# Thinning of cross-engine waits around the expert FFN, the layer-norm statistics and the output store, with an initial credit on the store semaphore

A Trainium2 kernel in raw Bass, reviewed for correctness before it was run.

## The reference

~~~python
import numpy as np
import jax
import jax.numpy as jnp
def _softmax(x, axis=-1):
    return jax.nn.softmax(x, axis=axis)
def _gelu(x):
    return jax.nn.gelu(x, approximate=True)
def _silu(x):
    return jax.nn.silu(x)
def _sigmoid(x):
    return jax.nn.sigmoid(x)
def _layernorm(x, axis=-1, eps=1e-05):
    m = jnp.mean(x, axis=axis, keepdims=True)
    v = jnp.var(x, axis=axis, keepdims=True)
    return (x - m) / jnp.sqrt(v + eps)
def _scatter_add(tgt, idx, src, axis=0):
    return tgt.at[idx].add(src)
def _segment_sum(src, seg, n):
    return jax.ops.segment_sum(src, seg, n)
kernel_name = 'mk_flamingo_gated_d1_seqx_r8_1fc653'
def setup_inputs(seed: int=0):
    np.random.seed(seed)
    _w = jnp.asarray
    def _rec_inputs():
        import jax
        import jax.numpy as jnp
        _rk = jax.random.key(seed)
        x = -0.0002928 + 1 * jax.random.normal(jax.random.fold_in(_rk, 1), (8, 256, 128), jnp.float32)
        _lenS = 256 - jax.random.randint(jax.random.fold_in(_rk, 7), (8,), 0, max(1, 256 // 4) + 1, jnp.int32)
        _lenS2 = 256 - jax.random.randint(jax.random.fold_in(_rk, 8), (8,), 0, max(1, 256 // 4) + 1, jnp.int32)
        _ctx_512P = jax.random.normal(jax.random.fold_in(_rk, 11), (8, 16, 64), jnp.float32)
        _ctx_512c = jax.random.dirichlet(jax.random.fold_in(_rk, 511), 0.3 * jnp.ones((16,), jnp.float32), (8, 256))
        _ctx_512t = jnp.einsum('bsk,bkd->bsd', _ctx_512c, _ctx_512P)
        _ctx_512t = _ctx_512t * jax.lax.rsqrt(jnp.mean(jnp.square(_ctx_512t)) + 1e-12) * 0.953939
        ctx_512 = 0.00222621 + 0.99962 * (_ctx_512t + 0.3 * jax.random.normal(jax.random.fold_in(_rk, 611), (8, 256, 64), jnp.float32))
        _g = jax.random.normal(jax.random.fold_in(_rk, 9001), (2, 1), jnp.float32)
        _g = jnp.sign(_g) * jnp.maximum(jnp.abs(_g), 1.0) + (_g == 0) * 1.0
        g_xattn = _g[0]
        g_ffn = _g[1]
        return (x, ctx_512, g_xattn, g_ffn)
    x, ctx_512, g_xattn, g_ffn = _rec_inputs()
    def _L0_xattn_setup():
        import jax, jax.numpy as jnp
        import numpy as np
        B, T, TC, C, CC, H = (2, 256, 64, 128, 64, 16)
        D = C // H
        def _heads(t):
            b, l, _ = t.shape
            return t.reshape(b, l, H, D).transpose(0, 2, 1, 3)
        key = jax.random.key(seed)
        ks = jax.random.split(key, 18)
        w = lambda k, i, o: jax.random.normal(k, (i, o), jnp.float32) / np.sqrt(i).astype(np.float32)
        return {'x': jax.random.normal(ks[0], (B, T, C), jnp.float32), 'cross_input': jax.random.normal(ks[1], (B, TC, CC), jnp.float32), 'Wk': w(ks[2], C, C), 'bk': jnp.zeros((C,), jnp.float32), 'Wq': w(ks[3], C, C), 'bq': jnp.zeros((C,), jnp.float32), 'Wv': w(ks[4], C, C), 'bv': jnp.zeros((C,), jnp.float32), 'Wck': w(ks[5], CC, C), 'bck': jnp.zeros((C,), jnp.float32), 'Wcq': w(ks[6], C, C), 'bcq': jnp.zeros((C,), jnp.float32), 'Wcv': w(ks[7], CC, C), 'bcv': jnp.zeros((C,), jnp.float32), 'Wp': w(ks[8], C, C), 'bp': jnp.zeros((C,), jnp.float32)}
    _L0_xattn_all = _L0_xattn_setup()
    _L0_xattn_in = {k: v for k, v in _L0_xattn_all.items() if k in ('Wk', 'bk', 'Wq', 'bq', 'Wv', 'bv', 'Wck', 'bck', 'Wcq', 'bcq', 'Wcv', 'bcv', 'Wp', 'bp')}
    del _L0_xattn_all
    def _L0_ffn_setup():
        import jax, jax.numpy as jnp
        import numpy as np
        from jax import lax
        TOP_K = 4
        N_GROUP = 4
        TOPK_GROUP = 2
        ROUTED_SCALE = 2.5
        NEG_INF = -1000000000.0
        def _route(xf, router_weight, router_bias):
            T = xf.shape[0]
            E = router_weight.shape[0]
            logits = xf @ router_weight.T
            scores = jax.nn.sigmoid(logits)
            s_choice = scores + router_bias
            per_group = E // N_GROUP
            sg = s_choice.reshape(T, N_GROUP, per_group)
            group_scores = lax.top_k(sg, 2)[0].sum(-1)
            _, gidx = lax.top_k(group_scores, TOPK_GROUP)
            gmask = jnp.zeros((T, N_GROUP), dtype=bool).at[jnp.arange(T)[:, None], gidx].set(True)
            masked = jnp.where(gmask[:, :, None], sg, NEG_INF).reshape(T, E)
            _, topk_idx = lax.top_k(masked, TOP_K)
            w = jnp.take_along_axis(scores, topk_idx, axis=1)
            w = w / (w.sum(-1, keepdims=True) + 1e-20) * ROUTED_SCALE
            combine = jnp.zeros((T, E), dtype=xf.dtype).at[jnp.arange(T)[:, None], topk_idx].add(w)
            return combine
        key = jax.random.key(seed)
        ks = jax.random.split(key, 6)
        B, S, H, I, E = (2, 256, 128, 64, 16)
        x = jax.random.normal(ks[0], (B, S, H), dtype=jnp.float32)
        router_weight = jax.random.normal(ks[1], (E, H), dtype=jnp.float32) * 0.02
        router_bias = jnp.zeros((E,), dtype=jnp.float32)
        w_gate = jax.random.normal(ks[2], (E, I, H), dtype=jnp.float32) * 0.02
        w_up = jax.random.normal(ks[3], (E, I, H), dtype=jnp.float32) * 0.02
        w_down = jax.random.normal(ks[4], (E, H, I), dtype=jnp.float32) * 0.02
        return {'x': x, 'router_weight': router_weight, 'router_bias': router_bias, 'w_gate': w_gate, 'w_up': w_up, 'w_down': w_down}
    _L0_ffn_all = _L0_ffn_setup()
    _L0_ffn_in = {k: v for k, v in _L0_ffn_all.items() if k in ('router_weight', 'router_bias', 'w_gate', 'w_up', 'w_down')}
    del _L0_ffn_all
    return {'x': x, 'ctx_512': ctx_512, 'g_xattn': g_xattn, 'g_ffn': g_ffn, 'L0_xattn_Wk': _L0_xattn_in['Wk'], 'L0_xattn_bk': _L0_xattn_in['bk'], 'L0_xattn_Wq': _L0_xattn_in['Wq'], 'L0_xattn_bq': _L0_xattn_in['bq'], 'L0_xattn_Wv': _L0_xattn_in['Wv'], 'L0_xattn_bv': _L0_xattn_in['bv'], 'L0_xattn_Wck': _L0_xattn_in['Wck'], 'L0_xattn_bck': _L0_xattn_in['bck'], 'L0_xattn_Wcq': _L0_xattn_in['Wcq'], 'L0_xattn_bcq': _L0_xattn_in['bcq'], 'L0_xattn_Wcv': _L0_xattn_in['Wcv'], 'L0_xattn_bcv': _L0_xattn_in['bcv'], 'L0_xattn_Wp': _L0_xattn_in['Wp'], 'L0_xattn_bp': _L0_xattn_in['bp'], 'L0_ffn_router_weight': _L0_ffn_in['router_weight'], 'L0_ffn_router_bias': _L0_ffn_in['router_bias'], 'L0_ffn_w_gate': _L0_ffn_in['w_gate'], 'L0_ffn_w_up': _L0_ffn_in['w_up'], 'L0_ffn_w_down': _L0_ffn_in['w_down']}
def reference(x, ctx_512, g_xattn, g_ffn, L0_xattn_Wk, L0_xattn_bk, L0_xattn_Wq, L0_xattn_bq, L0_xattn_Wv, L0_xattn_bv, L0_xattn_Wck, L0_xattn_bck, L0_xattn_Wcq, L0_xattn_bcq, L0_xattn_Wcv, L0_xattn_bcv, L0_xattn_Wp, L0_xattn_bp, L0_ffn_router_weight, L0_ffn_router_bias, L0_ffn_w_gate, L0_ffn_w_up, L0_ffn_w_down):
    import jax
    import jax.numpy as jnp
    def _L0_xattn_ref(x, cross_input, Wk, bk, Wq, bq, Wv, bv, Wck, bck, Wcq, bcq, Wcv, bcv, Wp, bp):
        import jax, jax.numpy as jnp
        import numpy as np
        B, T, TC, C, CC, H = (2, 256, 64, 128, 64, 16)
        D = C // H
        def _heads(t):
            b, l, _ = t.shape
            return t.reshape(b, l, H, D).transpose(0, 2, 1, 3)
        scale = np.float32(1.0 / np.sqrt(D))
        q = _heads(x @ Wq + bq)
        k = _heads(x @ Wk + bk)
        v = _heads(x @ Wv + bv)
        att = jnp.einsum('bhqd,bhkd->bhqk', q, k) * scale
        causal = jnp.tril(jnp.ones((T, T), bool))
        att = jnp.where(causal[None, None], att, -jnp.inf)
        y = jnp.einsum('bhqk,bhkd->bhqd', jax.nn.softmax(att, axis=-1), v)
        qc = _heads(x @ Wcq + bcq)
        kc = _heads(cross_input @ Wck + bck)
        vc = _heads(cross_input @ Wcv + bcv)
        attc = jnp.einsum('bhqd,bhkd->bhqk', qc, kc) * scale
        y = y + jnp.einsum('bhqk,bhkd->bhqd', jax.nn.softmax(attc, axis=-1), vc)
        y = y.transpose(0, 2, 1, 3).reshape(x.shape[0], T, C)
        return y @ Wp + bp
    def _L0_ffn_ref(x, router_weight, router_bias, w_gate, w_up, w_down):
        import jax, jax.numpy as jnp
        import numpy as np
        from jax import lax
        TOP_K = 4
        N_GROUP = 4
        TOPK_GROUP = 2
        ROUTED_SCALE = 2.5
        NEG_INF = -1000000000.0
        def _route(xf, router_weight, router_bias):
            T = xf.shape[0]
            E = router_weight.shape[0]
            logits = xf @ router_weight.T
            scores = jax.nn.sigmoid(logits)
            s_choice = scores + router_bias
            per_group = E // N_GROUP
            sg = s_choice.reshape(T, N_GROUP, per_group)
            group_scores = lax.top_k(sg, 2)[0].sum(-1)
            _, gidx = lax.top_k(group_scores, TOPK_GROUP)
            gmask = jnp.zeros((T, N_GROUP), dtype=bool).at[jnp.arange(T)[:, None], gidx].set(True)
            masked = jnp.where(gmask[:, :, None], sg, NEG_INF).reshape(T, E)
            _, topk_idx = lax.top_k(masked, TOP_K)
            w = jnp.take_along_axis(scores, topk_idx, axis=1)
            w = w / (w.sum(-1, keepdims=True) + 1e-20) * ROUTED_SCALE
            combine = jnp.zeros((T, E), dtype=xf.dtype).at[jnp.arange(T)[:, None], topk_idx].add(w)
            return combine
        B, S, H = x.shape
        E = w_gate.shape[0]
        xf = x.reshape(-1, H)
        combine = _route(xf, router_weight, router_bias)
        out = jnp.zeros_like(xf)
        for e in range(E):
            g = xf @ w_gate[e].T
            u = xf @ w_up[e].T
            y_e = jax.nn.silu(g) * u @ w_down[e].T
            out = out + combine[:, e:e + 1] * y_e
        return out.reshape(B, S, H)
    x = x + jnp.tanh(g_xattn[0]) * _L0_xattn_ref(_layernorm(x, axis=-1), ctx_512, L0_xattn_Wk, L0_xattn_bk, L0_xattn_Wq, L0_xattn_bq, L0_xattn_Wv, L0_xattn_bv, L0_xattn_Wck, L0_xattn_bck, L0_xattn_Wcq, L0_xattn_bcq, L0_xattn_Wcv, L0_xattn_bcv, L0_xattn_Wp, L0_xattn_bp)
    x = x + jnp.tanh(g_ffn[0]) * _L0_ffn_ref(_layernorm(x, axis=-1), L0_ffn_router_weight, L0_ffn_router_bias, L0_ffn_w_gate, L0_ffn_w_up, L0_ffn_w_down)
    return x
_drawn_inputs = setup_inputs
def setup_inputs(seed=0):
    import zlib
    import numpy as np
    out = dict(_drawn_inputs(seed))
    spreads = {'L0_xattn_bk': (0.0, 0.8),
     'L0_xattn_bq': (0.0, 0.563),
     'L0_xattn_bv': (0.0, 0.1),
     'L0_xattn_bck': (0.0, 0.8),
     'L0_xattn_bcq': (0.0, 0.483),
     'L0_xattn_bcv': (0.0, 0.1),
     'L0_xattn_bp': (0.0, 0.1),
     'L0_ffn_router_bias': (0.0, 0.8)}
    factors = {'L0_ffn_router_weight': 8.0,
     'L0_ffn_w_gate': 8.0,
     'L0_ffn_w_up': 8.0,
     'L0_ffn_w_down': 8.0}
    for name, (base, spread) in spreads.items():
        noise = np.random.default_rng([zlib.crc32(name.encode()), seed]).standard_normal(out[name].shape)
        drawn = base * np.exp(spread * noise) if base else spread * noise
        out[name] = jnp.asarray(drawn.astype(out[name].dtype))
    for name, factor in factors.items():
        out[name] = (out[name] * factor).astype(out[name].dtype)
    return out
~~~

## The kernel before

This version passed the check below.

Parts that the change does not touch are left out, as marked.

~~~python
import concourse.bass as bass
from concourse import mybir
from contextlib import ExitStack
FP32 = mybir.dt.float32
BF16 = mybir.dt.bfloat16
ALU = mybir.AluOpType
ACT = mybir.ActivationFunctionType
AX = mybir.AxisListType
B, T, C, CC, H, E, I = 8, 256, 128, 64, 16, 16, 64
D = C // H
NQ = T // 128
SCALE = D ** -0.5
EPS = 1e-5
NEG_INF = -1e9
MASKED = -1e30
PAD = -3e38
TAKEN = -2e38
TOP_GROUPS, TOP_EXPERTS, GROUPS = 2, 4, 4
ROUTED_SCALE = 2.5
PARTS = 3
STACK = PARTS * PARTS * D
SHIFT_ROW = STACK
VW = 32
SUM_COL = D
SELF, CROSS = 0, 1
NB = E * I // 128
# ... lines 27 to 36 left out
LAST_CHUNK = [max(c for c in range(NC2) if S2_GROUP[c] == g) for g in range(8)]
PV_SLOT = [LAST_CHUNK[g] + 2 for g in range(8)]
NP = 7
# ... lines 40 to 44 left out
SLOTS = NC2 + 3
# ... lines 46 to 50 left out
FFN_SLOT = [13, 15, 17, 18, 20, 22, 24, 26]
DOWN_SLOT = [20, 21, 22, 23, 24, 26, 28, 30]
RF = 4
MISC = [("y3", 0, -1), ("xnT", 1, 1), ("yT", 2, -1), ("qproj", 3, 1), ("wp", 4, -1), ("kproj", 5, 1),
        ("vproj", 6, 1), ("xn2T", 8, -1), ("shift_cross", 9, 0), ("route", 10, -1), ("y0", 11, 0), ("combT", 14, -1),
        ("y1", 16, 0), ("y2", 23, 0), ("shift_self", 26, 1)]
NMISC = len(MISC)
FIRST_TICK, LOOP_LO, LOOP_HI, LAST_TICK = -1, 1, 7, B
# ... lines 59 to 70 left out
def build(nc, x, ctxT, w_model, w_ctx, cols, rows, w_pairs, w_down_in, out):
    stack = ExitStack()
    with stack:
        def sb(name, shape, dt=FP32):
            return stack.enter_context(nc.sbuf_tensor(name, shape, dt))
        def sem(name):
            return stack.enter_context(nc.semaphore(name))
# ... lines 78 to 83 left out
        w_gate, w_up = w_pairs_sb[:, 0, :], w_pairs_sb[:, 1, :]
        w_down = sb("w_down", [128, NB, C])
        cols_sb = sb("cols_sb", [C, 6])
        bias_q = sb("bias_q", [C, 2])
# ... lines 88 to 131 left out
        combT = sb("combT", [E, T])
        comb = sb("comb", [128, NB, T])
        f_tanh, f_gate = sb("f_tanh", [128, T]), sb("f_gate", [128, T])
        f_h, f_hc = sb("f_h", [128, RF, T]), sb("f_hc", [128, RF, T])
        y_out = sb("y_out", [128, NQ, C])
        q_scr = nc.dram_tensor("q_scr", (2, PARTS, D, H, 2 * T), BF16).ap()
        k_scr = nc.dram_tensor("k_scr", (2, D, PARTS, H, 2 * T), BF16).ap()
        c_scr = nc.dram_tensor("c_scr", (E, T), FP32).ap()
        bank = [stack.enter_context(nc.psum_tensor(f"bank{n}", [128, 512], FP32)) for n in range(8)]
# ... lines 141 to 151 left out
        stats_done = sem("stats_done")
        rstd_done = sem("rstd_done")
        rstd_step = sem("rstd_step")
        xn_done = sem("xn_done")
# ... lines 156 to 174 left out
        stats2_done = sem("stats2_done")
        rstd2_done = sem("rstd2_done")
        rstd2_step = sem("rstd2_step")
        xn2_done = sem("xn2_done")
# ... lines 179 to 183 left out
        f_tanh_done = sem("f_tanh_done")
        f_gate_done = sem("f_gate_done")
        f_h_done = sem("f_h_done")
        f_hc_done = sem("f_hc_done")
        down_used = sem("down_used")
        out_done = sem("out_done")
        stored = sem("stored")
        pool_carrier, sp_carrier = sem("pool_carrier"), sem("sp_carrier")
        block = stack.enter_context(nc.Block())
# ... lines 193 to 206 left out
        def _(sp):
# ... lines 208 to 217 left out
            def tick(t, par):
                if on(t + 2):
                    ge(sp, x_loaded, (t + 2) * 32)
                    sp.sem_inc(sp_carrier, 1)
                    ge(sp, res_done, t + 1)
                    sp.sem_inc(sp_carrier, 1)
                    if on(t):
                        ge(sp, misc_free, misc_number(t - 1, "vproj") + 1)
                    load_x(t + 2 if isinstance(t, int) else (t + 2) % B, par)
                if on(t):
                    ge(sp, misc_free, misc_number(t, "shift_cross") + 1)
                    sp.dma_start(q_stack[SHIFT_ROW:SHIFT_ROW + 1, par, :, CROSS, :], shiftT[:, CROSS, :]).then_inc(shift_in[CROSS], 16)
                if on(t + 1):
                    b, p1 = t + 1, 1 - par
                    for n in range(PARTS):
                        ge(sp, split_done, b * 6 + n + 1)
                        sp.dma_start(q_scr[p1, n].rearrange("d h x -> h d x"), part[:, 0, n, :]).then_inc(part_stored, 16)
                    ge(sp, pv_done, (b - 1) * 8)
                    sp.sem_inc(sp_carrier, 1)
                    if isinstance(b, int) and b < 2:
                        sp.wait_ge(stack_cleared, 2 * b + 2)
                        sp.dma_start(k_stack[SHIFT_ROW:SHIFT_ROW + 1, p1], ones_row[:, :]).then_inc(ones_in, 16)
                    ge(sp, part_stored, b * 96 + 48)
                    for n in range(PARTS):
                        src = q_scr[p1, n].rearrange("d h x -> d (h x)").unsqueeze(1).broadcast_to([D, PARTS, H * 2 * T])
                        sp.dma_start(q_stack[n * PARTS * D:(n + 1) * PARTS * D, p1], src).then_inc(stack_in, 16)
                    sp.dma_start(q_stack[SHIFT_ROW:SHIFT_ROW + 1, p1], zero_row[:, :]).then_inc(stack_in, 16)
                    for n in range(PARTS):
                        ge(sp, split_done, b * 6 + PARTS + n + 1)
                        sp.dma_start(k_scr[p1, :, n].rearrange("d h x -> h d x"), part[:, 1, n, :]).then_inc(part_stored, 16)
                    ge(sp, part_stored, b * 96 + 96)
                    for n in range(PARTS):
                        src = k_scr[p1].rearrange("d n h x -> (d n) (h x)")
                        sp.dma_start(k_stack[n * PARTS * D:(n + 1) * PARTS * D, p1], src).then_inc(stack_in, 16)
                    ge(sp, misc_free, misc_number(t, "shift_self") + 1)
                    sp.dma_start(q_stack[SHIFT_ROW:SHIFT_ROW + 1, p1, :, SELF, :], shiftT[:, SELF, :]).then_inc(shift_in[SELF], 16)
                if on(t - 1):
                    ge(sp, out_done, t)
                    sp.dma_start(out[t - 1].rearrange("(n p) c -> p n c", p=128), y_out[:, :, :]).then_inc(stored, 16)
            ticks(sp, tick)
            sp.wait_ge(x_loaded, 32 * (LOOP_HI - 1 + 3))
            sp.wait_ge(stored, 16 * B)
            sp.wait_ge(part_stored, 96 * B)
            sp.wait_ge(comb_stored, 16 * B)
        @block.gpsimd
        def _(pool):
            nc.gpsimd.memset(ident[:, :], 0.0).then_inc(const_step, 1)
            nc.gpsimd.memset(minus_half[:, :], -0.5).then_inc(const_step, 1)
            nc.gpsimd.memset(causal[:, :, :], 0.0).then_inc(const_step, 1)
            nc.gpsimd.memset(ident_b[:, :], 0.0).then_inc(const_step, 1)
            nc.gpsimd.memset(zero_row[:, :], 0.0).then_inc(const_step, 1)
            nc.gpsimd.memset(ones_row[:, :], 1.0).then_inc(const_step, 1)
            pool.wait_ge(const_step, 6)
            nc.gpsimd.affine_select(out=ident[:, :], in_=ident[:, :], compare_op=ALU.not_equal, fill=1.0, base=0,
                                    pattern=[[-1, 128]], channel_multiplier=1).then_inc(const_made, 1)
            nc.gpsimd.affine_select(out=ident_b[:, :], in_=ident_b[:, :], compare_op=ALU.not_equal, fill=1.0, base=0,
                                    pattern=[[-1, 128]], channel_multiplier=1).then_inc(const_made, 1)
            nc.gpsimd.affine_select(out=causal[:, :, :], in_=causal[:, :, :], compare_op=ALU.is_ge, fill=MASKED, base=0,
                                    pattern=[[0, 4], [-1, 128]], channel_multiplier=1).then_inc(const_made, 1)
            def clear_values():
                v = v_ext[:, :, :, :, :, :].rearrange("p a k n h v -> p (a k n h) v")
                nc.gpsimd.memset(v, 0.0).then_inc(const_step, 1)
                pool.wait_ge(const_step, 7)
                nc.gpsimd.memset(v[:, :, SUM_COL:SUM_COL + 1], 1.0).then_inc(v_cleared, 1)
            def rstd(mv, rs, ready, b, step, done):
                pool.wait_ge(ready, b + 1)
                pool.sem_inc(pool_carrier, 1)
                nc.gpsimd.tensor_scalar(rs[:, :], mv[:, :, 1], EPS, None, ALU.add).then_inc(step, 1)
                pool.wait_ge(step, 1)
                pool.sem_clear(step)
                nc.gpsimd.tensor_tensor(rs[:, :], rs[:, :], minus_half[:, :], ALU.pow).then_inc(done, 1)
            def split(t, b, kind):
                src, rem = proj[:, kind, :], rest[:, kind, :]
                prt = part[:, kind]
                n = b * 6 + 3 * kind
                pool.wait_ge(misc_free, misc_number(t, ("qproj", "kproj")[kind]) + 1)
                ge(pool, part_stored, b * 96 - 48 + 48 * kind)
                pool.sem_inc(pool_carrier, 1)
                nc.gpsimd.tensor_scalar(prt[:, 0, :], src, 1.0, None, ALU.mult).then_inc(split_done, 1)
                pool.wait_ge(split_done, n + 1)
                nc.gpsimd.tensor_tensor(rem, src, prt[:, 0, :], ALU.subtract).then_inc(split_step, 1)
                pool.wait_ge(split_step, 1)
                pool.sem_clear(split_step)
                nc.gpsimd.tensor_scalar(prt[:, 1, :], rem, 1.0, None, ALU.mult).then_inc(split_done, 1)
                pool.wait_ge(split_done, n + 2)
                nc.gpsimd.tensor_tensor(prt[:, 2, :], rem, prt[:, 1, :], ALU.subtract).then_inc(split_done, 1)
            def mask(b, s):
                _, kt, h0, nh, q0 = S2_CHUNKS[s]
                pool.wait_ge(exp_done, b * NC2 + s + 1)
                pool.sem_inc(pool_carrier, 1)
                p = probs[:, s % NP, :].rearrange("p (h q) -> p h q", h=nh)[:, :, 0:128]
                nc.gpsimd.affine_select(out=p, in_=p, compare_op=ALU.is_ge, fill=0.0, base=0,
                                        pattern=[[0, nh], [1, 128]], channel_multiplier=-1).then_inc(mask_done, 1)
            def spread_weights(t, b):
                pool.wait_ge(misc_free, misc_number(t, "combT") + 1)
                pool.sem_inc(pool_carrier, 1)
                pool.dma_start(c_scr, combT[:, :]).then_inc(comb_stored, 16)
                pool.wait_ge(comb_stored, b * 16 + 16)
                pool.sem_inc(pool_carrier, 1)
                for e2 in range(2):
                    src = c_scr.rearrange("(j e) t -> e j t", e=2)[e2].partition_broadcast(I)
                    pool.dma_start(comb[e2 * I:(e2 + 1) * I, :, :], src).then_inc(comb_in, 16)
            def combine(b, j):
                pool.wait_ge(f_h_done, b * NB + j + 1)
                if j == 0:
                    pool.wait_ge(comb_in, b * 32 + 32)
                ge(pool, down_used, b * NB + max(j + 1 - RF, 0))
                nc.gpsimd.tensor_tensor(f_hc[:, j % RF, :], f_h[:, j % RF, :], comb[:, j, :], ALU.mult).then_inc(f_hc_done, 1)
            def tick(t, par):
                for s in range(SLOTS):
                    if s == 0 and on(t + 1):
                        rstd(mean1, rstd1, stats_done, t + 1, rstd_step, rstd_done)
                        if isinstance(t, int) and t == FIRST_TICK:
                            clear_values()
                    if on(t) and s < SELF_C2:
                        mask(t, s)
                    if s == 4 and on(t + 1):
                        split(t, t + 1, 0)
                    if s == 7 and on(t + 1):
                        split(t, t + 1, 1)
                    if s == 6 and on(t - 1):
                        rstd(mean2, rstd2, stats2_done, t - 1, rstd2_step, rstd2_done)
                    if s == 12 and on(t + 1):
                        b, p1 = t + 1, 1 - par
                        pool.wait_ge(x_loaded, b * 32 + 32)
                        if isinstance(t, int) and t == FIRST_TICK:
                            pool.wait_ge(gate_made, 3)
                        if on(b - 2):
                            ge(pool, misc_free, misc_number(t, "wp") + 1)
                        nc.gpsimd.tensor_tensor(x_res[:, p1], x_in[:, p1],
                                                bp_row[:, :].unsqueeze(1).broadcast_to([128, NQ, C]), ALU.add).then_inc(res_done, 1)
                    if s == misc_slot("combT") and on(t - 1):
                        spread_weights(t, t - 1)
                    for j in range(NB):
                        if s == max(FFN_SLOT[j] + 1, 15) and on(t - 1):
                            combine(t - 1, j)
            ticks(pool, tick)
        @block.scalar
        def _(act):
            act.wait_ge(w_rest, 48)
            nc.scalar.activation(gate[:, 0:2], gates, ACT.Tanh).then_inc(gate_made, 1)
            act.wait_ge(scaled, 1)
            def take(t, name):
                act.wait_ge(misc_ready, misc_number(t, name) + 1)
            def evacuate_pv(b, i):
                act.wait_ge(pv_done, b * 8 + 2 * i + 2)
                prev = misc_batch_number(b, f"y{i - 2}") if i >= 2 else misc_batch_number(b - 1, f"y{i + 2}")
                if i >= 2 or on(b - 1):
                    ge(act, misc_ready, prev + 1)
                nc.scalar.activation(y_raw[:, i % 2, :], pv_bank[:, :], ACT.Copy).then_inc(pv_copied, 1)
            def tick(t, par):
                p1 = 1 - par
                for s in range(SLOTS):
                    if on(t) and s < NC2:
                        act.wait_ge(exp_scores, t * NC2 + s + 1)
                        old = s - NP
                        if old >= 0:
                            act.wait_ge(pv_done, t * 8 + S2_GROUP[old] + 1)
                        else:
                            ge(act, pv_done, (t - 1) * 8 + S2_GROUP[old + NC2] + 1 if not isinstance(t, int) or t > 0 else 0)
                        nc.scalar.activation(probs[:, s % NP, :], exp_bank[s % 2][:, :], ACT.Exp).then_inc(exp_done, 1)
                    for j in range(NB):
                        if s == FFN_SLOT[j] and on(t - 1):
                            b = t - 1
                            act.wait_ge(gu_ready, b * NB + j + 1)
                            ge(act, f_gate_done, b * NB + j)
                            nc.scalar.activation(f_tanh[:, :], gu_bank[:, 0:T], ACT.Tanh, scale=0.5).then_inc(f_tanh_done, 1)
                    if s == misc_slot("xnT") and on(t + 1):
                        take(t, "xnT")
                        nc.scalar.activation(xnT[:, :], misc[:, 0:T], ACT.Copy).then_inc(misc_free, 1)
                    if s == misc_slot("yT") and on(t - 1):
                        take(t, "yT")
                        nc.scalar.activation(yT[:, :], misc[:, 0:T], ACT.Identity, bias=bias_v[:, :]).then_inc(misc_free, 1)
                    if s == misc_slot("qproj") and on(t + 1):
                        take(t, "qproj")
                        ge(act, split_done, (t + 1) * 6)
                        nc.scalar.activation(proj[:, 0, 0:T], misc[:, 0:T], ACT.Identity, bias=bias_q[:, 0:1], scale=SCALE)
                        nc.scalar.activation(proj[:, 0, T:2 * T], misc[:, T:2 * T], ACT.Identity, bias=bias_q[:, 1:2],
                                             scale=SCALE).then_inc(misc_free, 1)
                    if s == misc_slot("kproj") and on(t + 1):
                        take(t, "kproj")
                        nc.scalar.activation(proj[:, 1, 0:T], misc[:, 0:T], ACT.Identity, bias=cols_sb[:, 2:3])
                        nc.scalar.activation(proj[:, 1, T:2 * T], misc[:, T:2 * T], ACT.Identity,
                                             bias=cols_sb[:, 3:4]).then_inc(misc_free, 1)
                    if s == misc_slot("vproj") and on(t + 1):
                        take(t, "vproj")
                        act.wait_ge(v_cleared, 1)
                        for kind in (SELF, CROSS):
                            last = nc.scalar.activation(
                                v_ext[:, p1, kind, :, :, 0:D],
                                misc[:, kind * T:(kind + 1) * T].rearrange("p (n h d) -> p n h d", n=NQ, d=D), ACT.Copy)
                        last.then_inc(misc_free, 1)
                    if s == misc_slot("xn2T") and on(t - 1):
                        take(t, "xn2T")
                        nc.scalar.activation(xn2T[:, :], misc[:, 0:T], ACT.Copy).then_inc(misc_free, 1)
                    if s == misc_slot("route") and on(t - 1):
                        take(t, "route")
                        nc.scalar.activation(r_tanh[:, :, :], misc[:, 0:NQ * E].rearrange("p (n e) -> p n e", n=NQ), ACT.Tanh,
                                             scale=0.5).then_inc(misc_free, 1)
                    if s == misc_slot("combT") and on(t - 1):
                        take(t, "combT")
                        nc.scalar.activation(combT[:, :], misc[0:E, 0:T], ACT.Copy).then_inc(misc_free, 1)
                    for i in range(4):
                        if s == PV_SLOT[2 * i + 1] and on(t):
                            evacuate_pv(t, i)
            ticks(act, tick)
        @block.tensor
        def _(pe):
# ... lines 426 to 498 left out
                elif name == "vproj":
                    for n in range(NQ):
                        pe.matmul(misc[:, n * 128:(n + 1) * 128], xnT[:, n * 128:(n + 1) * 128], w_v, start=True, stop=True)
                    for n in range(NQ):
                        last = pe.matmul(misc[:, T + n * 128:T + (n + 1) * 128], ctx_in[:, p1, n * 128:(n + 1) * 128], w_cv,
                                         start=True, stop=True)
                elif name in ("shift_cross", "shift_self"):
                    kind = CROSS if name == "shift_cross" else SELF
                    pe.wait_ge(max_taken, b * NC1 + (NC1 if kind == CROSS else SELF_C1))
                    for n in range(NQ):
                        last = pe.transpose(misc[0:H, n * 128:(n + 1) * 128], row_max[:, kind, n, :], ident[:, :])
                elif name in ("y0", "y1", "y2", "y3"):
                    i = int(name[1])
                    pe.wait_ge(pv_copied, b * 4 + i + 1)
                    for qt in range(NQ):
                        for g in range(2):
                            last = pe.transpose(misc[:, (qt * 2 + g) * 128:(qt * 2 + g + 1) * 128],
                                                y_raw[:, i % 2, g * T + qt * 128:g * T + (qt + 1) * 128], ident[:, :])
                elif name == "yT":
                    pe.wait_ge(y_done, b + 1)
                    last = transposes(misc, lambda n: y[:, n, :])
                elif name == "wp":
                    pe.wait_ge(misc_free, misc_number(t, "yT") + 1)
                    for n in range(NQ):
                        last = pe.matmul(misc[:, n * 128:(n + 1) * 128], yT[:, n * 128:(n + 1) * 128], w_p, start=True, stop=True)
                elif name == "xn2T":
                    pe.wait_ge(xn2_done, b + 1)
                    last = transposes(misc, lambda n: xn2[:, n, :])
                elif name == "route":
                    pe.wait_ge(misc_free, misc_number(t, "xn2T") + 1)
                    for n in range(NQ):
                        last = pe.matmul(misc[:, n * E:(n + 1) * E], xn2T[:, n * 128:(n + 1) * 128], w_router, start=True, stop=True)
                elif name == "combT":
                    pe.wait_ge(comb_done, b + 1)
                    for n in range(NQ):
                        last = pe.transpose(misc[0:E, n * 128:(n + 1) * 128], r_w[:, n, :], ident[:, :])
                last.then_inc(misc_ready, 1)
            def gate_up(b, j):
                ge(pe, f_h_done, b * NB + j)
                e0 = slice(j * 128, (j + 1) * 128)
                pe.matmul(gu_bank[:, 0:T], w_gate[:, e0], xn2T[:, :], start=True, stop=True)
                pe.matmul(gu_bank[:, T:2 * T], w_up[:, e0], xn2T[:, :], start=True, stop=True).then_inc(gu_ready, 1)
            def down(b, j):
                pe.wait_ge(f_hc_done, b * NB + j + 1)
                if j == 0:
                    ge(pe, out_done, b)
                for n in range(NQ):
                    last = pe.matmul(down_bank[:, n * 128:(n + 1) * 128], f_hc[:, j % RF, n * 128:(n + 1) * 128], w_down[:, j, :],
                                     start=j == 0 and n == 0, stop=j == NB - 1 and n == NQ - 1)
                last.then_inc(down_used, 1)
            def tick(t, par):
                for s in range(SLOTS):
                    for off, k in M1_SLOTS.get(s, []):
                        if on(t + off):
                            max_chunk(t + off, (par + off) % 2, k)
                    if on(t) and s < NC2:
                        exp_chunk(t, par, s)
                    for g in range(8):
                        if s == PV_SLOT[g] and on(t):
                            weigh_values(t, par, g)
                    for name, slot, off in MISC:
                        if slot == s and on(t + off):
                            misc_use(t, par, name, off)
                    for j in range(NB):
                        if s == FFN_SLOT[j] and on(t - 1):
                            gate_up(t - 1, j)
                    for j in range(NB):
                        if s == DOWN_SLOT[j] and on(t - 1):
                            down(t - 1, j)
            ticks(pe, tick)
        @block.vector
        def _(dve):
            for pads in (r_gin, r_gtop, r_ein, r_etop):
                nc.vector.memset(pads[:, :, :], PAD)
            def scale_constants():
                dve.wait_ge(w_first, 48)
                dve.wait_ge(w_rest, 48)
                nc.vector.tensor_scalar(bias_q[:, :], cols_sb[:, 0:2], SCALE, None, ALU.mult)
                nc.vector.tensor_tensor(bias_v[:, :], cols_sb[:, 4:5], cols_sb[:, 5:6], ALU.add).then_inc(scaled, 1)
                dve.wait_ge(gate_made, 1)
                nc.vector.tensor_scalar(gate[:, 2:3], gate[:, 1:2], ROUTED_SCALE / 2, None, ALU.mult).then_inc(gate_made, 1)
                nc.vector.tensor_scalar(bp_row[:, :], rows_sb[:, 0:C], gate[:, 0:1], None, ALU.mult).then_inc(gate_made, 1)
            def clear_stacks():
                for n in range(2):
# ... lines 583 to 597 left out
            def take_max(b, k):
# ... lines 599 to 602 left out
                nc.vector.tensor_reduce(row_max[:, kind, qt, h0:h0 + nh], max_bank[k % 2][:, :].rearrange("p (h k) -> p h k", h=nh),
                                        AX.X, ALU.max).then_inc(max_taken, 1)
            def shift(t, b, name, kind):
                dve.wait_ge(misc_ready, misc_number(t, name) + 1)
# ... lines 607 to 629 left out
            def route(b):
# ... lines 631 to 638 left out
                                             ALU.add))
                nc.vector.tensor_tensor(r_pair[:, :, 0:3], grouped[:, :, 0:3], grouped[:, :, 1:4], ALU.add)
                nc.vector.tensor_tensor(r_pair[:, :, 3:5], grouped[:, :, 0:2], grouped[:, :, 2:4], ALU.add)
                step(nc.vector.tensor_tensor(r_pair[:, :, 5:6], grouped[:, :, 0:1], grouped[:, :, 3:4], ALU.add))
                step(nc.vector.tensor_reduce(r_gin[:, :, 0:GROUPS], r_pair[:, :, :].rearrange("p (n g) k -> p n g k", n=NQ), AX.X, ALU.max))
                for n in range(NQ):
                    step(nc.vector.max(r_g8[:, n, :], r_gin[:, n, :]))
                step(nc.vector.tensor_copy(r_gtop[:, :, 0:TOP_GROUPS], r_g8[:, :, 0:TOP_GROUPS]))
                for n in range(NQ):
                    step(nc.vector.match_replace(r_gout[:, n, :], r_gtop[:, n, :], r_gin[:, n, :], TAKEN))
                step(nc.vector.tensor_scalar(r_gsel[:, :, :], r_gout[:, :, 0:GROUPS], TAKEN, None, ALU.is_equal))
                step(nc.vector.tensor_scalar(r_gpen[:, :, :], r_gsel[:, :, :], -NEG_INF, NEG_INF, ALU.mult, ALU.add))
                per = E // GROUPS
                for n in range(NQ):
                    o = r_ein[:, n, 0:E].rearrange("p (g e) -> p g e", g=GROUPS)
                    ch = r_choice[:, n, :].rearrange("p (g e) -> p g e", g=GROUPS)
                    step(nc.vector.tensor_tensor(o, ch, r_gsel[:, n, :].unsqueeze(2).broadcast_to([128, GROUPS, per]), ALU.mult))
                    step(nc.vector.tensor_tensor(o, o, r_gpen[:, n, :].unsqueeze(2).broadcast_to([128, GROUPS, per]), ALU.add))
                for n in range(NQ):
                    step(nc.vector.max(r_e8[:, n, :], r_ein[:, n, :]))
                step(nc.vector.tensor_copy(r_etop[:, :, 0:TOP_EXPERTS], r_e8[:, :, 0:TOP_EXPERTS]))
                for n in range(NQ):
                    step(nc.vector.match_replace(r_eout[:, n, :], r_etop[:, n, :], r_ein[:, n, :], TAKEN))
                step(nc.vector.tensor_scalar(r_sel[:, :, :], r_eout[:, :, 0:E], TAKEN, None, ALU.is_equal))
                ge(dve, misc_ready, misc_batch_number(b - 1, "combT") + 1 if not isinstance(b, int) or b > 0 else 0)
                step(nc.vector.tensor_tensor(r_sel[:, :, :], r_sel[:, :, :], r_score[:, :, :], ALU.mult))
                step(nc.vector.tensor_reduce(r_sum[:, :], r_sel[:, :, :], AX.X, ALU.add))
                step(nc.vector.tensor_scalar(r_sum[:, :], r_sum[:, :], 1e-20, None, ALU.add))
                step(nc.vector.reciprocal(r_sum[:, :], r_sum[:, :]))
                dve.sem_clear(route_step)
                nc.vector.scalar_tensor_tensor(out=r_w[:, :, :], in0=r_sel[:, :, :], scalar=gate[:, 2:3],
                                               in1=r_sum[:, :].unsqueeze(2).broadcast_to([128, NQ, E]),
                                               op0=ALU.mult, op1=ALU.mult).then_inc(comb_done, 1)
            def expert_products(b, j):
                dve.wait_ge(f_tanh_done, b * NB + j + 1)
                nc.vector.scalar_tensor_tensor(out=f_gate[:, :], in0=f_tanh[:, :], scalar=1.0, in1=gu_bank[:, 0:T],
                                               op0=ALU.add, op1=ALU.mult).then_inc(f_gate_done, 1)
                dve.wait_ge(f_gate_done, b * NB + j + 1)
                ge(dve, f_hc_done, b * NB + max(j + 1 - RF, 0))
                nc.vector.tensor_tensor(f_h[:, j % RF, :], f_gate[:, :], gu_bank[:, T:2 * T], ALU.mult).then_inc(f_h_done, 1)
            def tick(t, par):
                p1 = 1 - par
                for s in range(SLOTS):
                    if s == 0 and on(t + 1):
                        b = t + 1
                        dve.wait_ge(x_loaded, b * 32 + 32)
                        ge(dve, rstd_done, b)
                        stats(x_in[:, p1], stats1, mean1, ln1_step, stats_done)
                    if s == misc_slot("y3") and on(t - 1):
                        merge(t, t - 1, 3)
                    if s == 1 and on(t + 1):
                        b = t + 1
                        dve.wait_ge(rstd_done, b + 1)
                        ge(dve, misc_ready, misc_batch_number(b - 1, "xnT") + 1 if not isinstance(b, int) or b > 0 else 0)
                        normalise(x_in[:, p1], mean1, rstd1, xn, xn_done)
                        if isinstance(t, int) and t == FIRST_TICK:
                            scale_constants()
                            clear_stacks()
                    for off, k in M1_SLOTS.get(s, []):
                        if on(t + off):
                            take_max(t + off, k)
                    if s == misc_slot("wp") and on(t - 1):
                        b = t - 1
                        dve.wait_ge(misc_ready, misc_number(t, "wp") + 1)
                        dve.wait_ge(res_done, b + 1)
                        ge(dve, out_done, b)
                        nc.vector.scalar_tensor_tensor(out=x1[:, :, :], in0=misc[:, 0:T].rearrange("p (n c) -> p n c", n=NQ),
                                                       scalar=gate[:, 0:1], in1=x_res[:, 1 - par], op0=ALU.mult, op1=ALU.add)\
                            .then_inc(misc_free, 1)
                        dve.wait_ge(misc_free, misc_number(t, "wp") + 1)
                        ge(dve, rstd2_done, b)
                        stats(x1, stats2, mean2, ln2_step, stats2_done)
                    if s == misc_slot("xn2T") - 1 and on(t - 1):
                        b = t - 1
                        dve.wait_ge(rstd2_done, b + 1)
                        ge(dve, misc_ready, misc_batch_number(b - 1, "xn2T") + 1 if not isinstance(b, int) or b > 0 else 0)
                        normalise(x1, mean2, rstd2, xn2, xn2_done)
                    if s == misc_slot("route") + 1 and on(t - 1):
                        dve.wait_ge(misc_free, misc_number(t, "route") + 1)
                        route(t - 1)
                    if s == misc_slot("shift_cross") and on(t):
                        shift(t, t, "shift_cross", CROSS)
                    if s == misc_slot("shift_self") and on(t + 1):
                        shift(t, t + 1, "shift_self", SELF)
                    for i in range(3):
                        if s == misc_slot(f"y{i}") and on(t):
                            merge(t, t, i)
                    for j in range(NB):
                        if s == FFN_SLOT[j] and on(t - 1):
                            expert_products(t - 1, j)
                    if s == SLOTS - 1 and on(t - 1):
                        b = t - 1
                        dve.wait_ge(down_used, b * NB + NB)
                        ge(dve, stored, b * 16)
                        nc.vector.tensor_tensor(y_out[:, :, :], down_bank[:, 0:T].rearrange("p (n c) -> p n c", n=NQ), x1[:, :, :],
                                                ALU.add).then_inc(out_done, 1)
            ticks(dve, tick)
_P = "L0_xattn_"
_F = "L0_ffn_"
def kernel(**inputs):
    import numpy as np
    import concourse.bacc as bacc
    from concourse.bass_utils import run_bass_kernel_spmd
    a = {k: np.asarray(v) for k, v in inputs.items()}
    p = lambda n: a[_P + n]
    ins = {
        "x": a["x"], "ctxT": a["ctx_512"].transpose(2, 0, 1),
        "w_model": np.concatenate([p("Wq"), p("Wcq"), p("Wk"), p("Wv"), p("Wp"), a[_F + "router_weight"].T], axis=1),
        "w_ctx": np.concatenate([p("Wck"), p("Wcv")], axis=1),
        "cols": np.stack([p("bq"), p("bcq"), p("bk"), p("bck"), p("bv"), p("bcv")], axis=1),
        "rows": np.concatenate([p("bp"), a[_F + "router_bias"], a["g_xattn"], a["g_ffn"]]),
        "w_pairs": np.stack([a[_F + n].transpose(2, 0, 1).reshape(C, E * I) for n in ("w_gate", "w_up")], axis=1),
        "w_down": a[_F + "w_down"].transpose(0, 2, 1).reshape(NB, 128, C).transpose(1, 0, 2),
    }
    nc = bacc.Bacc("TRN2", target_bir_lowering=False, num_devices=1)
    arrays, args = {}, []
    for name, v in ins.items():
        v = np.ascontiguousarray(v)
        arrays["in_" + name] = v
        args.append(nc.dram_tensor("in_" + name, v.shape, mybir.dt.from_np(v.dtype), kind="ExternalInput").ap())
    out = nc.dram_tensor("out", (B, T, C), FP32, kind="ExternalOutput").ap()
    build(nc, *args, out)
    r = run_bass_kernel_spmd(nc, [arrays], core_ids=[0])
    return r.results[0]["out"]
~~~

## The change

The change removes semaphore waits that can ask for zero in the rolled loop, or that repeat an ordering already given by a longer chain. In the FFN, only chunks that reuse a ring slot or single buffer within the same batch keep an explicit wait; reuse across batches relies on the gate, combine, down and output chain. Waits that the vector engine made on its own output, or on a reciprocal deviation it had already waited for, are dropped. The `stored` semaphore gets 16 in advance, so the wait before `y_out` is rewritten becomes an ordinary `b * 16 + 16` for every batch.

~~~diff
--- before.py
+++ after.py
@@ -253,11 +253,12 @@
                     sp.dma_start(q_stack[SHIFT_ROW:SHIFT_ROW + 1, p1, :, SELF, :], shiftT[:, SELF, :]).then_inc(shift_in[SELF], 16)
                 if on(t - 1):
                     ge(sp, out_done, t)
                     sp.dma_start(out[t - 1].rearrange("(n p) c -> p n c", p=128), y_out[:, :, :]).then_inc(stored, 16)
+            sp.sem_inc(stored, 16)
             ticks(sp, tick)
             sp.wait_ge(x_loaded, 32 * (LOOP_HI - 1 + 3))
-            sp.wait_ge(stored, 16 * B)
+            sp.wait_ge(stored, 16 * B + 16)
             sp.wait_ge(part_stored, 96 * B)
             sp.wait_ge(comb_stored, 16 * B)
         @block.gpsimd
         def _(pool):
@@ -320,9 +321,10 @@
             def combine(b, j):
                 pool.wait_ge(f_h_done, b * NB + j + 1)
                 if j == 0:
                     pool.wait_ge(comb_in, b * 32 + 32)
-                ge(pool, down_used, b * NB + max(j + 1 - RF, 0))
+                if j >= RF:
+                    pool.wait_ge(down_used, b * NB + j + 1 - RF)
                 nc.gpsimd.tensor_tensor(f_hc[:, j % RF, :], f_h[:, j % RF, :], comb[:, j, :], ALU.mult).then_inc(f_hc_done, 1)
             def tick(t, par):
                 for s in range(SLOTS):
                     if s == 0 and on(t + 1):
@@ -379,9 +381,10 @@
                     for j in range(NB):
                         if s == FFN_SLOT[j] and on(t - 1):
                             b = t - 1
                             act.wait_ge(gu_ready, b * NB + j + 1)
-                            ge(act, f_gate_done, b * NB + j)
+                            if j:
+                                act.wait_ge(f_gate_done, b * NB + j)
                             nc.scalar.activation(f_tanh[:, :], gu_bank[:, 0:T], ACT.Tanh, scale=0.5).then_inc(f_tanh_done, 1)
                     if s == misc_slot("xnT") and on(t + 1):
                         take(t, "xnT")
                         nc.scalar.activation(xnT[:, :], misc[:, 0:T], ACT.Copy).then_inc(misc_free, 1)
@@ -533,16 +536,15 @@
                     for n in range(NQ):
                         last = pe.transpose(misc[0:E, n * 128:(n + 1) * 128], r_w[:, n, :], ident[:, :])
                 last.then_inc(misc_ready, 1)
             def gate_up(b, j):
-                ge(pe, f_h_done, b * NB + j)
+                if j:
+                    pe.wait_ge(f_h_done, b * NB + j)
                 e0 = slice(j * 128, (j + 1) * 128)
                 pe.matmul(gu_bank[:, 0:T], w_gate[:, e0], xn2T[:, :], start=True, stop=True)
                 pe.matmul(gu_bank[:, T:2 * T], w_up[:, e0], xn2T[:, :], start=True, stop=True).then_inc(gu_ready, 1)
             def down(b, j):
                 pe.wait_ge(f_hc_done, b * NB + j + 1)
-                if j == 0:
-                    ge(pe, out_done, b)
                 for n in range(NQ):
                     last = pe.matmul(down_bank[:, n * 128:(n + 1) * 128], f_hc[:, j % RF, n * 128:(n + 1) * 128], w_down[:, j, :],
                                      start=j == 0 and n == 0, stop=j == NB - 1 and n == NQ - 1)
                 last.then_inc(down_used, 1)
@@ -673,17 +675,17 @@
                 dve.wait_ge(f_tanh_done, b * NB + j + 1)
                 nc.vector.scalar_tensor_tensor(out=f_gate[:, :], in0=f_tanh[:, :], scalar=1.0, in1=gu_bank[:, 0:T],
                                                op0=ALU.add, op1=ALU.mult).then_inc(f_gate_done, 1)
                 dve.wait_ge(f_gate_done, b * NB + j + 1)
-                ge(dve, f_hc_done, b * NB + max(j + 1 - RF, 0))
+                if j >= RF:
+                    dve.wait_ge(f_hc_done, b * NB + j + 1 - RF)
                 nc.vector.tensor_tensor(f_h[:, j % RF, :], f_gate[:, :], gu_bank[:, T:2 * T], ALU.mult).then_inc(f_h_done, 1)
             def tick(t, par):
                 p1 = 1 - par
                 for s in range(SLOTS):
                     if s == 0 and on(t + 1):
                         b = t + 1
                         dve.wait_ge(x_loaded, b * 32 + 32)
-                        ge(dve, rstd_done, b)
                         stats(x_in[:, p1], stats1, mean1, ln1_step, stats_done)
                     if s == misc_slot("y3") and on(t - 1):
                         merge(t, t - 1, 3)
                     if s == 1 and on(t + 1):
@@ -700,14 +702,12 @@
                     if s == misc_slot("wp") and on(t - 1):
                         b = t - 1
                         dve.wait_ge(misc_ready, misc_number(t, "wp") + 1)
                         dve.wait_ge(res_done, b + 1)
-                        ge(dve, out_done, b)
                         nc.vector.scalar_tensor_tensor(out=x1[:, :, :], in0=misc[:, 0:T].rearrange("p (n c) -> p n c", n=NQ),
                                                        scalar=gate[:, 0:1], in1=x_res[:, 1 - par], op0=ALU.mult, op1=ALU.add)\
                             .then_inc(misc_free, 1)
                         dve.wait_ge(misc_free, misc_number(t, "wp") + 1)
-                        ge(dve, rstd2_done, b)
                         stats(x1, stats2, mean2, ln2_step, stats2_done)
                     if s == misc_slot("xn2T") - 1 and on(t - 1):
                         b = t - 1
                         dve.wait_ge(rstd2_done, b + 1)
@@ -728,9 +728,9 @@
                             expert_products(t - 1, j)
                     if s == SLOTS - 1 and on(t - 1):
                         b = t - 1
                         dve.wait_ge(down_used, b * NB + NB)
-                        ge(dve, stored, b * 16)
+                        dve.wait_ge(stored, b * 16 + 16)
                         nc.vector.tensor_tensor(y_out[:, :, :], down_bank[:, 0:T].rearrange("p (n c) -> p n c", n=NQ), x1[:, :, :],
                                                 ALU.add).then_inc(out_done, 1)
             ticks(dve, tick)
 _P = "L0_xattn_"
~~~

## The check

The check is the build for the chip, then a run in the instruction-level simulator with its race detector on. The run must end, and the outputs must be finite and agree with the reference within bounds. The ways it can end:

A. it passes
B. a data race: two accesses to the same memory (SBUF, PSUM or DRAM) that nothing orders, a PSUM bank conflict among them
C. a semaphore race: a wait that different increments can meet, or an increment or clear that is not ordered with a wait and can change what the wait sees
D. deadlock or hang: instructions wait on each other for ever, whether the build finds the cycle, the simulator stops, or the run times out
E. NaN or inf turns up in an output or on the way
F. wrong values: finite, but they differ from the reference by more than the check allows
G. a read of memory that was never written or still holds another tile's data, or an access out of bounds
H. the build refuses the kernel: no space, an operand or instruction that the hardware rules do not allow, or a check of the builder such as low-precision accumulation
I. the chip stops the program with an error

## The review, before the run

The change mostly removes waits, so the main risk is a reuse that nothing orders any more. Each removed edge is traced for batch b, whose FFN runs in tick b+1.

**`gu_bank`, PE `gate_up(b, 0)`.** The wait `f_h_done >= b*NB` is gone. In tick b, PE ran `down(b-1, 7)` behind `pe.wait_ge(f_hc_done, b * NB + j + 1)`, which is 8b there. Pool raised that count after `f_h_done >= 8b`, so DVE's last read of `gu_bank` is over. Safe.

**`f_tanh`, ACT chunk 0.** The wait on `f_gate_done` is gone. ACT still waits for `gu_ready >= 8b+1`. That increment comes from the PE matmul above, which follows `f_h(b-1, 7)`, and that follows `f_gate(b-1, 7)`. Safe.

**`f_h` ring, DVE j < 4.** Slot j was last read by Pool's `combine(b-1, j+4)`. At the last slot of tick b, DVE executed `dve.wait_ge(down_used, b * NB + NB)` for batch b-1, which is 8b. PE reached that count only after `f_hc_done >= 8b`. Safe. For j >= 4 the threshold is the old one; j = 4 asks for 8b+1, which is `combine(b, 0)`.

**`f_hc` ring, Pool j < 4.** The last reader is `down(b-1, j+4)`. Pool waits for `f_h_done >= 8b+1+j`, raised by DVE after it waited for `down_used >= 8b`. Safe. For j = 4..7 the threshold 8b+j-3 names `down(b, j-4)`. At j = 3 the old `max(...)` gave 0, so the split at `j >= RF` is exact.

**`down_bank`, PE `down(b, 0)`.** This is the PSUM conflict candidate, because `ge(pe, out_done, b)` is gone. PE waits for `f_hc_done >= 8b+1`, behind Pool, behind DVE's `f_h(b, 0)`. DVE issued that product after the `y_out` addition of batch b-1. A later DVE completion covers earlier DVE work, as the passing version already relies on with `bias_q` and `scaled`. Safe.

**`x1`, written at "wp".** DVE no longer waits on its own `out_done`. The wait on `misc_ready` for "wp" follows yT on ACT. That follows `pe.wait_ge(y_done, b + 1)`, raised by the y3 merge that DVE runs in slot 0 of the same tick, after the previous `y_out` addition. This chain also holds in ticks 7 and 8, where `on(t + 1)` is false and the rstd chain is absent. The body of `merge` is not shown. One `y_done` per batch, raised at the last merge, is the only reading that fits its wait.

**`mean1`, `mean2`.** DVE already waited for `rstd_done >= b` before normalising batch b-1, and likewise for `rstd2_done`. Both removed waits are duplicates.

**`comb`, `combT`.** Their reuse passes through `f_hc_done`, then PE, then "combT" and `misc_free`. None of the removed waits belongs to that path.

**`stored`.** SP runs `sp.sem_inc(stored, 16)` before any store. Batch b asks for 16b+16, which is the credit plus stores 0..b-1. At b = 0 only the credit can satisfy the wait, since store 0 needs `out_done >= 1`, which comes after that wait. Each later store follows the previous DVE wait in the same way, so two stores never overlap. The final wait of 144 equals 16 + 8*16. No deadlock: the credit depends on no later work.

The credit is the place that deserves the least trust. The Trainium skill's "DMA: Bandwidth & Descriptors" asks for a dedicated DMA semaphore that is zero at first use, and this one holds 16. Every increment of it and every wait on it is a multiple of 16 and the increments are ordered, so a value or race check has nothing to object to. A builder rule against mixing sequencer and DMA increments is the remaining doubt.

Shapes, layouts, arithmetic and PSUM start flags are unchanged. Symbolic thresholds use the same forms as elsewhere, such as `b * 96 - 48`. Peeled ticks and loop trips see the same batch numbers.

Chances: A 86%, B 4%, C 4%, D 1%, E 0.5%, F 1%, G 0.5%, H 2%, I 1%.

Forecast: A

## The result

The version passed the check.

## Which parts matter

Each of these was run through the same check:

- the change without its part at lines 257 to 259 (from `ticks(sp, tick)`) of the kernel before: deadlocked ("DeadlockException: Deadlock detected! / simulate(): machine quiescent with 10 timeline(s) still parked — deadlock: /   core 0 I-1318: parked on SemWait { wait: SyncWait { sync_type: semaphore, id: 124, ant_name: Some("exp_scores"), wait_mode: sem_ge_reg, wait_value: None, wait_reg: Some("Activation_tmp_1315") }, receive_overhead_ns: 4 }")
- the change without its part at lines 324 to 383 (from `ge(pool, down_used, b * NB + max(j + 1 - RF, 0))`) of the kernel before: passed the check
- the change without its part at lines 537 to 544 (from `ge(pe, f_h_done, b * NB + j)`) of the kernel before: passed the check

## Why

The part with the credit on `stored` is the one part that a run shows to be needed. The DVE wait `dve.wait_ge(stored, b * 16 + 16)` stands before the `y_out` addition that raises `out_done`. On SP, `ge(sp, out_done, t)` stands before the store that raises `stored`.

For batch 0, DVE asks for 16 before its addition, and SP cannot issue store 0 until `out_done` is 1. Without `sp.sem_inc(stored, 16)` each waits for the other. The run without the part at lines 257 to 259 deadlocked. That part holds both the credit and the final wait.

The printed message names only an Activation timeline parked on `exp_scores`, a semaphore outside this cycle. That it stalled downstream of DVE is inferred from the code; the message does not list the other nine timelines.

With the credit, batch b's threshold of 16b + 16 means the credit plus stores 0 to b-1, so `y_out` is never rewritten under its own store. The last wait, `16 * B + 16` = 144, counts the credit and eight stores. Two slips would leave no wait unmet (both not run). Keeping `b * 16` beside the credit would let batch b overwrite `y_out` during store b-1. Keeping `16 * B` at the end would let SP finish before the last store lands.

The FFN reuse waits that remain sit where a slot or a single buffer comes round within one batch. In `combine`, `if j >= RF:` asks at j = 4 for `down_used` 8b + 1, which is `down(b, 0)`, the reader of `f_hc` slot 0. Writing `j > RF` would drop that wait. In slot 20 PE issues `gate_up(b, 4)` before `down(b, 0)`, so `f_h_done` would not cover the read (not run).

Across batches the order comes from one long chain. At its last slot DVE waits for `down_used` at `b * NB + NB`. PE reached that count only after `pe.wait_ge(f_hc_done, b * NB + j + 1)`, which Pool raised after `f_h_done`. So the next batch finds `gu_bank`, `f_tanh` and both rings drained.

`down_bank` leans on DVE order. `down(b, 0)` follows `f_hc`, which follows `f_h(b, 0)`, which DVE issues after the `y_out` addition that read the bank.

The old waits were tried in two places. With lines 324 to 383 (Pool and ACT) or lines 537 to 544 (PE) left as before, the kernel passed. So neither removal is needed by the rest. That the new forms suffice for this check is shown by the full version passing.

The DVE removals were not run apart. By the code, `ge(dve, rstd_done, b)` repeats the wait made before normalising batch b-1, and likewise for `rstd2_done`. The dropped `out_done` wait before `x1` is covered through `y_done`, "yT", ACT and "wp".

The evidence does not settle the bodies of `ge`, `ticks` and `merge`, which are not shown. No run separates the credit from the final wait, though by the code the absence of the credit alone closes the cycle. No run shows whether the thinning saves any time.

## On a chip

For `stored`, the simulator pass does not test the Trainium skill's rule in "DMA: Bandwidth & Descriptors" that a DMA semaphore be zero at its first DMA use; by the code `stored` holds 16 then. Nothing shown runs this version on a chip, so whether that matters there is open.

## The review in hindsight

The forecast of A was right. The deciding step was counting `stored` from batch 0: "At b = 0 only the credit can satisfy the wait, since store 0 needs `out_done >= 1`, which comes after that wait." The run without lines 257 to 259 deadlocked, as that sentence implies.

Replacing each removed FFN edge by a named chain, with batch numbers, closed the race suspicions, and the split at `j >= RF` was checked at j = 3 and j = 4. The remaining 2% on H for a builder rule against mixing sequencer and DMA increments did not materialise; the build accepted it. For `down_bank` the review rests on a later DVE completion covering earlier DVE work. It says so and points to `scaled` as a precedent in the version that passed, and the detector raised nothing.

## What to carry to other kernels

When a wait's threshold is raised by one transfer so that it is never zero, find the credit that meets it on the first trip, and check that the credit is issued before anything that depends on the wait. Then check that every other wait on that semaphore, the final one included, is raised by the same amount. Where DMA completions raise the semaphore, check also the rule named under "On a chip" that it be zero at its first DMA use, which a credit given beforehand goes against. In a deadlock report, the parked instruction may wait on a semaphore outside the cycle, so trace the first-trip waits of the changed semaphore as well. When a wait is dropped, write down the chain that still orders the reuse, separately for reuse within a batch and across batches.
